# A change to a kernel

A Trainium2 kernel in raw Bass. Each change is traced through the code before it is run; then its result is given, and at the end why.

## The inputs

From the reference program:

~~~python
kernel_name = 'mk_adaln_d2_jaxref_r8_f4f94f'
~~~

The reference program's inputs, by name, type and shape:

~~~text
L0_attn_hidden_states: float32 [8, 512, 128]
L0_attn_Wq: float32 [128, 1024]
L0_attn_Wk: float32 [128, 256]
L0_attn_Wv: float32 [128, 256]
L0_attn_Wo: float32 [1024, 128]
L0_ffn_gate_w: float32 [8, 128]
L0_ffn_w1: float32 [8, 128, 512]
L0_ffn_w2: float32 [8, 512, 128]
L0_c: float32 [8, 128]
L0_wmod: float32 [128, 768]
L1_attn_w_q: float32 [128, 128]
L1_attn_w_k: float32 [128, 128]
L1_attn_w_v: float32 [128, 128]
L1_attn_w_o: float32 [128, 128]
L1_attn_rel_emb: float32 [65, 8]
L1_ffn_W1: float32 [8, 128, 512]
L1_ffn_b1: float32 [8, 512]
L1_ffn_W2: float32 [8, 512, 128]
L1_ffn_b2: float32 [8, 128]
L1_ffn_Wr: float32 [128, 8]
L1_ffn_br: float32 [8]
L1_c: float32 [8, 128]
L1_wmod: float32 [128, 768]
~~~

## The kernel

This version passes the check below. Parts that the changes do not touch are left out, as marked.

~~~python
from contextlib import ExitStack
import concourse.bass as bass
import numpy as np
from concourse import mybir
F32 = mybir.dt.float32
BF16 = mybir.dt.bfloat16
U32 = mybir.dt.uint32
ALU = mybir.AluOpType
ACT = mybir.ActivationFunctionType
AX = mybir.AxisListType
P = 128
B, S, D = 8, 512, 128
NT = S // P
BANK = 512
H0, KV0, HD0 = 16, 4, 64
# ... lines 16 to 18 left out
CH = 16
NCH = P // CH
GRP = 4
# ... lines 22 to 24 left out
HALF = 4
# ... lines 26 to 29 left out
KP = KV0 // 2
VW = KV0 * HD0
CW = 3 * P
NU = H0 // GRP * NT
MAX, BV, AUX, CTX = 4, 5, 6, 7
# ... lines 35 to 43 left out
QUAD = 32
QG = P // QUAD
QC = CH // QG
# ... lines 47 to 60 left out
        self.engine, self.seen = engine, {}
    def wait_ge(self, sem, value):
        if value > self.seen.get(sem.name, 0):
            self.engine.wait_ge(sem, value)
            self.seen[sem.name] = value
# ... lines 66 to 68 left out
    def mark(self, ins):
        self.n += 1
        ins.then_inc(self.sem, 1)
    def wait(self):
        self.waits.wait_ge(self.sem, self.n)
# ... lines 74 to 76 left out
        self.of = of
# ... lines 78 to 80 left out
class Order:
    def __init__(self, aux=0, pool=0):
        self.steps, self.aux, self.pool, self.count = [], aux, pool, {}
    def add(self, kind, aux=0, pool=0, **of):
        s = Step(kind, **of)
        s.aux, s.n = self.aux, self.count.get(kind, 0)
        self.aux += aux
        self.pool += pool
        s.pool = self.pool
        self.count[kind] = s.n + 1
        self.steps.append(s)
        return s
# ... lines 93 to 137 left out
def build(nc, t, out):
    ctx = ExitStack()
    with ctx:
        def sb(name, shape, dt=F32):
            return ctx.enter_context(nc.sbuf_tensor(name, shape, dt))
        def semaphore(name):
            return ctx.enter_context(nc.semaphore(name))
        psum = ctx.enter_context(nc.psum_tensor("psum", [P, 8, BANK], F32))
# ... lines 146 to 151 left out
        ident_bf = sb("ident_bf", [P, P], BF16)
        neg_ident = sb("neg_ident", [P, P], BF16)
        ones_bf = sb("ones_bf", [P, P], BF16)
        ones_col = sb("ones_col", [P, QUAD])
# ... lines 156 to 159 left out
        causal = sb("causal", [P, P], BF16)
# ... lines 161 to 164 left out
        prob = sb("prob", [P, 2, 4 * BANK])
        causal_f = prob[:, 0, 0:P]
        colmax = sb("colmax", [P, 2, BANK], BF16)
        rowmax = sb("rowmax", [P, 2, GRP], BF16)
        hT = sb("hT", [P, 2, S])
        rope_a = sb("rope_a", [P, 2, S])
        rope_b = sb("rope_b", [P, 2, S])
        raw = sb("raw", [P, 2, S])
# ... lines 173 to 185 left out
        def carve(shape, restart=False):
            if restart:
                Arena.at = 0
            n = int(np.prod(shape))
            a = arena[:, Arena.at:Arena.at + n]
            Arena.at += n
            assert Arena.at <= ARENA, Arena.at
            names = "abcd"[:len(shape)]
            if len(shape) == 1:
                return a
            return a.rearrange(f"p ({' '.join(names)}) -> p {' '.join(names)}",
                               **{k: v for k, v in zip(names, shape)})
# ... lines 198 to 202 left out
        wq = carve([D * H0 * HD0 // P])
        wk = carve([KP * P])
        wv = carve([KV0 * HD0])
        rope0 = carve([2, S])
        kq = ffw[:, :]
# ... lines 208 to 216 stand in the diff
        carve([B * NT, D], restart=True)
        hid0 = carve([2, FC, 4 * CAP])
        assert Arena.at <= attention_at
        Arena.at = attention_at
# ... lines 221 to 228 left out
        prob_rest = rope_a[:, 0, 0:NT * B * E].rearrange("p (n b e) -> p n b e", n=NT, b=B)
        parts = [a[:, :, :].rearrange("p a s -> p (a s)").bitcast(BF16)[:, 0:3 * S].rearrange("p (c s) -> p c s", c=3)
                 for a in (rope_b, raw)]
        tables_at = ARENA - TABLES1
        assert Arena.at <= tables_at
        Arena.at = tables_at
# ... lines 235 to 247 left out
        Arena.at = back_at
# ... lines 249 to 288 left out
        earlier = leave([P // 2]).bitcast(BF16)
# ... lines 290 to 297 left out
        more = lists[:, 0:E * TILES_OF].rearrange("p (e k) -> p e k", e=E)
# ... lines 299 to 308 left out
        Arena.at = H1 * S + S
        y_sum = carve([2, SLOTS // P, D])
        y_out = carve([SENT, SLOTS // P, D])
        both = carve([B, 2, NT, D])
        parts_dram = nc.dram_tensor("qk_parts", (B, 2, P, 3, S), BF16, kind="Internal").ap()
        q_dram = nc.dram_tensor("q_copies", (B, QUAD, H1, S), F32, kind="Internal").ap()
# ... lines 315 to 321 left out
            z = b % 2 if L else which == "f"
            return (tok, SC_A, SH_A, z) if which == "a" else (tok, SC_B, SH_B, z)
        def q_copy(b, a):
# ... lines 325 to 331 stand in the diff
            return psum[:, 2 * (n % 2):2 * (n % 2) + 2, :].rearrange("p k c -> p (k c)")
        def chunk(a, c):
            return a.rearrange("p (h q) -> p h q", q=P)[:, :, c * CH:(c + 1) * CH]
        def probs_of(i):
            r, at = PROB_AT[i]
            return prob1[r][:, at // BANK:at // BANK + i + 1, :]
        def block_probs(r, j, h):
            a = probs_of(r + 2)[:, j, h * P:(h + 1) * P]
            if j > r:
                return a.unsqueeze(1)
            first = probs_of(r)[:, j, h * P:(h + 1) * P]
            return bass.AP(first.tensor, first.offset, [list(a.ap[0]), [a.offset - first.offset, 2], [1, P]])
        def pair_probs(r, c, before, q):
            at = c * CH + q * QC
            if r < before:
                a = probs_of(r + 2)[:, r + 2 - before, at:at + QC]
                pair = [0, 2]
            else:
                a = probs_of(r)[:, r - before, at:at + QC]
                other = probs_of(r + 2)[:, r + 2 - before, at:at + QC]
                pair = [other.offset - a.offset, 2]
            return bass.AP(a.tensor, a.offset, [list(a.ap[0]), pair, [P, GRP], [1, QC]])
        band_values = psum[:, BV, 0:BANK // 2].rearrange("p (c w h j) -> p c w h j", c=NCH, w=2, h=GRP)
        def band_round(r, i):
            chunks = [(q, 2 * q + r, 0) for q in range(3)]
            if r < 2:
                chunks.append((3, 6 + r, 0))
            elif i:
                chunks.append((3, r - 2, 1))
            return chunks
# ... lines 362 to 372 stand in the diff
        turn_of, back1_of, hrow_of, rank_of, gains_of, fold_of = {}, {}, {}, {}, {}, {}
        bv_of, cm1_at, cm1_counts = {}, {}, {"v": 0, "a": 0}
        def finish_rotations():
# ... lines 376 to 382 stand in the diff
            if L:
                z = 0
            else:
# ... lines 386 to 389 left out
            s = add("project", aux=1, pool=1 if not L and b == 0 else 2, L=L, what=what, b=b, i=i, z=z,
                    prev=turned["last"][z])
            projected[L, what, b, i] = s
            turned["pending"].append(s)
        def tokens(L, which, b):
            tokened[L, which, b] = add("tokens", aux=1, L=L, which=which, b=b)
        def stat(L, which, b):
            st_of[L, which, b] = add("stat", pool=2, L=L, which=which, b=b)
# ... lines 398 to 426 left out
        def attention(order_of_units, first, side, late_side, end):
            st = units
            for b in range(B):
                for q, i, k0 in order_of_units:
                    units.append({"b": b, "q": q, "m": q // 2, "i": i, "k0": k0, "n": len(units)})
            def scores(u):
                add("scores", u=u)
# ... lines 434 to 442 stand in the diff
                f()
                finish_rotations()
            scores(st[0])
            add("maxima", u=st[0])
            scores(st[1])
            for n, u in enumerate(st):
                add("shift", u=u)
                add("exp", u=u)
                for f in side.get(n, []):
# ... lines 452 to 459 stand in the diff
                    add("values", u=st[n - 1])
                finish_rotations()
                if n:
# ... lines 463 to 469 stand in the diff
        def barrier():
            add("barrier")
        prepare_steps = [prepare0(b) for b in range(B)]
# ... lines 473 to 476 left out
        side, late_side = {}, {}
        for b in range(B):
            n = b * NU
            for k, step in (((1, K1), (2, Q0 + 4), (3, Q0 + 5), (5, Q0 + 6), (6, Q0 + 7)) if b else
                            ((0, Q0 + 2), (2, K1), (3, Q0 + 4), (4, Q0 + 5), (5, Q0 + 6), (6, Q0 + 7))):
# ... lines 482 to 488 stand in the diff
                for k, step in ((4, STAT), (5, CENTER), (8, V0), (11, Q0 + 1)):
                    late_side.setdefault(n + k, []).append(prepare_steps[b + 1][step])
            if b:
                out0, out1, out2, out3, tok, stat_f, center_f, norm_f, router = finish0(b - 1)
                for k, f in ((0, out0), (4, out1), (8, out2), (12, out3), (13, stat_f), (14, center_f), (15, norm_f)):
                    side.setdefault(n + k, []).append(f)
                for k, f in ((12, tok), (15, router)):
                    late_side.setdefault(n + k, []).append(f)
            if b == HALF + 1:
                for k, f in enumerate(select(0)):
                    late_side.setdefault(n + 4 * (k // 2) + k % 2, []).append(f)
# ... lines 500 to 503 left out
        order0 = [(q, i, k0) for q in range(2 * KP) for i, k0 in ((3, 0), (1, 4), (2, 0), (0, 4))]
        attention(order0, first, side, late_side, barrier)
        def split_prob(half):
            split_at[half] = add("split_prob", pool=2, half=half)
        def before_gather(b):
# ... lines 509 to 551 left out
        def keys_out(b, at=0):
            add("parts_out", what="key", b=b, at=at)
        def queries_out(b, at=0):
            add("parts_out", what="query", b=b, at=at)
        def copy_out(b, a, at=0):
            add("copy_out", b=b, a=a, at=at)
        def stack(what, b, r, at=0):
            add("stack", what=what, b=b, r=r, at=at)
        def qload(a, q, at=0):
# ... lines 561 to 691 left out
        late_side = {}
# ... lines 693 to 714 left out
        attention1(side, late_side)
# ... lines 716 to 723 left out
                  weights_f, scatter(1), scatter(2), tile(5), rank_f, place_f, row_f, scatter(3), scatter(4), tile(6),
                  send_f):
            f()
# ... lines 727 to 733 stand in the diff
                                   "d_router", "d_fill", "d_table2"))
        d_parts = {w: semaphore(f"d_parts_{w}") for w in ("key", "query")}
        d_qf = semaphore("d_qf")
        d_qx = [semaphore(f"d_qx{z}") for z in range(2)]
        d_stack = [{w: semaphore(f"d_stack_{w}{z}") for w in ("key", "query")} for z in range(2)]
        d_out = [semaphore(f"d_out{b}") for b in range(B)]
        d_sent = [semaphore(f"d_sent{z}") for z in range(2)]
        d_pack = [semaphore(f"d_pack{z}") for z in range(PACKS)]
        d_got = [semaphore(f"d_got{z}") for z in range(SENT)]
        d_y = [semaphore(f"d_y{z}") for z in range(SENT)]
        d_both = [semaphore(f"d_both{b}") for b in range(B)]
        tables_ready, row_ready, tiles_ready = (semaphore(n) for n in ("tables_ready", "row_ready", "tiles_ready"))
        turn2_full, got_ready, up2_full, hid2_done, down2_full, y2_drained, y2_ready, out_ready = (
            semaphore(n) for n in ("turn2_full", "got_ready", "up2_full", "hid2_done", "down2_full", "y2_drained",
                                   "y2_ready", "out_ready"))
        meet = semaphore("meet")
        mod_exp, silu_ready, mod_full, mod_ready, consts_ready = (
            semaphore(n) for n in ("mod_exp", "silu_ready", "mod_full", "mod_ready", "consts_ready"))
        aux_full, aux_drained, pool_done, dve_chain = (
# ... lines 753 to 759 stand in the diff
        colmax_ready = {"v": colmax_dve, "a": colmax_act}
        scored1, colmax1_dve, colmax1_act, max_full, max_done, shifted1, prob1_ready = (
            semaphore(n) for n in ("scored1", "colmax1_dve", "colmax1_act", "max_full", "max_done", "shifted1",
                                   "prob1_ready"))
        colmax1_ready = {"v": colmax1_dve, "a": colmax1_act}
        bv_full, bv_done, folded, ctx1_drained = (
            semaphore(n) for n in ("bv_full", "bv_done", "folded", "ctx1_drained"))
        r_shift, r_exp, router_done, e_shift, e_exp, rw_ready = (
            semaphore(n) for n in ("r_shift", "r_exp", "router_done", "e_shift", "e_exp", "rw_ready"))
        split_cast, parts_cast, onehot_ready, gathered, xin_done, gate_full, gate_done = (
            semaphore(n) for n in ("split_cast", "parts_cast", "onehot_ready", "gathered", "xin_done", "gate_full",
                                   "gate_done"))
        up_full, hid_done, down_full, y_done, slots_full, back_ready, backed, x1_ready = (
            semaphore(n) for n in ("up_full", "hid_done", "down_full", "y_done", "slots_full", "back_ready", "backed",
                                   "x1_ready"))
        band_ready, band_full, band_done, slots_chosen = (
            semaphore(n) for n in ("band_ready", "band_full", "band_done", "slots_chosen"))
# ... lines 777 to 784 left out
        with nc.Block() as block:
            @block.sync
            def _(sp):
# ... lines 788 to 794 left out
                sp.dma_start(causal_f, t["causal"]).then_inc(d_x, 16)
# ... lines 796 to 798 left out
                for e in range(E + 1):
                    sp.dma_start(sent_tiles[e * TILES_OF:(e + 1) * TILES_OF],
                                 t["empty"].unsqueeze(0).to_broadcast([TILES_OF, SLOTS, ROW])).then_inc(d_fill, 16)
                for s in order.steps:
# ... lines 803 to 821 left out
                    elif s.kind == "copy_out":
                        b, a = s["b"], s["a"]
                        w.wait_ge(scored1, s["at"])
                        w.wait_ge(pool_done, rotated[1, "query", b, 0].pool)
                        sp.dma_start(q_copy(b, a), q_copies[:, a, :]).then_inc(d_qf, 16)
                    elif s.kind == "parts_out":
                        b, what = s["b"], s["what"]
                        which = 0 if what == "key" else 1
                        w.wait_ge(scored1, s["at"])
                        w.wait_ge(pool_done, rotated[1, what, b, 0].pool)
                        sp.dma_start(parts_dram[b, which], part[:, which, :, :]).then_inc(d_parts[what], 16)
                    elif s.kind == "stack":
                        b, what, r = s["b"], s["what"], s["r"]
                        which, pp, stack = ((0, PARTS_K[r], k_st) if what == "key" else (1, PARTS_Q[r], q_st))
                        w.wait_ge(scored1, s["at"])
                        w.wait_ge(d_parts[what], 16 * (b + 1))
# ... lines 838 to 845 left out
                    elif s.kind == "qload":
# ... lines 847 to 852 left out
                        w.wait_ge(d_qf, 16 * QC * (b + 1))
                        sp.dma_start(qx[QUAD * q:QUAD * (q + 1), a % 2, :, q * P:(q + 1) * P],
                                     q_dram[b, :, GRP * g:GRP * (g + 1), q * P:(q + 1) * P]).then_inc(d_qx[a % 2], 16)
# ... lines 856 to 891 left out
            def _(pe):
                w = Waits(pe)
                def mm(o, lhsT, rhs, start, stop=True):
                    return pe.matmul(o, lhsT, rhs, start=start, stop=stop, skip_group_check=True)
# ... lines 896 to 931 left out
                for s in order.steps:
# ... lines 933 to 965 left out
                    elif k == "project":
# ... lines 967 to 969 left out
                        else:
                            weight = (wk if s["what"] == "key" else wq)[:, i * P:(i + 1) * P]
                        w.wait_ge(d_w1 if L else d_w0, W1 if L else W0)
                        w.wait_ge(aux_drained, max(s.aux, drained(normed_h[L, "a", b])))
                        mm(psum[:, AUX, :], weight, hT[:, b % 2 if L else 0, :], True).then_inc(aux_full, 1)
                    elif k == "value0":
                        w.wait_ge(aux_drained, max(s.aux, drained(normed_h[0, "a", s["b"]])))
                        for n in (2 * s["half"], 2 * s["half"] + 1):
                            ins = mm(psum[:, AUX, (n % 2) * 256:(n % 2 + 1) * 256], hT[:, 0, n * P:(n + 1) * P], wv,
                                     start=(n % 2 == 0))
                        ins.then_inc(aux_full, 1)
                    elif k == "scores":
                        u = s["u"]
                        b, q, m, i, n = (u[x] for x in ("b", "q", "m", "i", "n"))
                        z = b % 2
                        w.wait_ge(prob_ready, n - 1)
# ... lines 986 to 999 stand in the diff
                        by, value = cm_at[n]
                        w.wait_ge(colmax_ready[by], value)
                        w.wait_ge(ctx_drained, n - 2)
                        w.wait_ge(max0_done, n)
                        for h in range(GRP):
                            ins = mm(psum[:, CTX, h * P:(h + 1) * P], colmax[:, n % 2, h * P:(h + 1) * P],
                                     ident_bf[:, :], start=(h == 0))
                        ins.then_inc(max0_full, 1)
                    elif k == "shift":
                        u = s["u"]
                        i, n = u["i"], u["n"]
# ... lines 1011 to 1017 stand in the diff
                        u = s["u"]
                        b, m, i, n = (u[x] for x in ("b", "m", "i", "n"))
                        w.wait_ge(prob_ready, n + 1)
                        w.wait_ge(aux_drained, drained(value_of[b, 1]))
# ... lines 1022 to 1038 stand in the diff
                        b, g, i, h0, nh, n = (u[x] for x in ("b", "g", "i", "h0", "nh", "n"))
                        W = nh * P
                        r0 = 64 * (b % 2)
                        w.wait_ge(prob1_ready, n - 1)
                        w.wait_ge(d_stack[b % 2]["key"], stack_value(b))
                        w.wait_ge(d_stack[b % 2]["query"], stack_value(b))
                        mm(slot(n)[:, i * W:(i + 1) * W], ident_bf[:, :],
                           causal[:, :].unsqueeze(1).to_broadcast([P, nh, P]), True)
                        for j in range(i + 1):
                            for a in range(nh):
                                h = GRP * g + h0 + a
                                mm(slot(n)[:, j * W + a * P:j * W + (a + 1) * P],
                                   k_st[r0:r0 + ROWS, h, j * P:(j + 1) * P], q_st[r0:r0 + ROWS, h, i * P:(i + 1) * P],
                                   start=(j * W // BANK < i * W // BANK and j * W % BANK == 0 and a == 0))
# ... lines 1053 to 1072 left out
                    elif k == "shift1":
                        u = s["u"]
                        i, nh, n = u["i"], u["nh"], u["n"]
                        W = nh * P
                        w.wait_ge(max_done, n + 1)
                        for j in range(0, i + 1, BANK // W):
                            nj = min(BANK // W, i + 1 - j)
# ... lines 1080 to 1087 left out
                    elif k == "bv":
# ... lines 1089 to 1092 left out
                        for c in range(NCH // 2 * half, NCH // 2 * (half + 1)):
                            for before in range(2 if c < 2 else 1):
                                ws = slice(0, 2) if r or not before else slice(1, 2)
                                for q in range(QG):
                                    rows = slice(QUAD * q, QUAD * (q + 1))
# ... lines 1098 to 1122 left out
                    elif k == "out_proj":
                        b, i = s["b"], s["i"]
                        w.wait_ge(pool_done, late_of[b, 2 * KP - 1, i].pool)
# ... lines 1126 to 1135 left out
                    elif k == "sel_load":
                        half = s["half"]
                        rows = HALF * E
# ... lines 1139 to 1145 left out
                    elif k == "sel_transposed":
                        rows = HALF * E
# ... lines 1148 to 1206 left out
                    elif k == "slots":
                        r = s["r"]
                        rows = HALF * E
                        w.wait_ge(aux_drained, drained(sel_at[r // rows]))
# ... lines 1211 to 1213 left out
                        mm(psum[:, r % 4, :], ident_bf[0:rows, r % rows:r % rows + 1].to_broadcast([rows, P]),
                           pos_bf[:, r // rows, :], start=True).then_inc(slots_full, 1)
# ... lines 1216 to 1244 left out
                    elif k == "finish1":
                        w.wait_ge(aux_drained, max(s.aux, drained(back1_of[s["b"]])))
                        mm(psum[:, AUX, :], wo1, ctx1T, True).then_inc(aux_full, 1)
# ... lines 1248 to 1288 left out
            def _(act):
# ... lines 1290 to 1303 left out
                act.activation(mod_e[:, :, :], modc[:, :, :], ACT.Exp, scale=-1.0).then_inc(mod_exp, 1)
                for s in order.steps:
# ... lines 1306 to 1308 left out
                    elif k == "xload":
                        b = s["b"]
                        w.wait_ge(x_full, b + 1)
                        act.copy(xT[:, b * S:(b + 1) * S], psum[:, b % 4, :]).then_inc(x_loaded, 1)
                    elif k == "tokens":
# ... lines 1314 to 1317 left out
                        act.copy(tok, psum[:, AUX, :].rearrange("p (n d) -> p n d", n=NT)).then_inc(aux_drained, 1)
# ... lines 1319 to 1325 left out
                    elif k == "project":
# ... lines 1327 to 1330 left out
                        act.copy(raw[:, z, :], psum[:, AUX, :]).then_inc(aux_drained, 1)
                    elif k == "value0":
                        b, half = s["b"], s["half"]
                        w.wait_ge(aux_full, s.aux + 1)
                        if b >= 2:
                            w.wait_ge(ctx_full, (b - 1) * NU)
                        act.copy(v0[b % 2][:, 2 * half:2 * half + 2, :],
                                 psum[:, AUX, :].rearrange("p (n d) -> p n d", n=2)).then_inc(aux_drained, 1)
                    elif k == "scores" and s["u"]["i"] == 0:
                        u = s["u"]
# ... lines 1341 to 1353 stand in the diff
                        w.wait_ge(scored1, n + 1)
                        act.copy(colmax[:, n % 2, :], slot(n)[:, 0:BANK]).then_inc(colmax1_act, 1)
                    elif k == "exp1":
                        u = s["u"]
                        G, i, h0, nh, n = (u[x] for x in ("G", "i", "h0", "nh", "n"))
                        W = nh * P
# ... lines 1360 to 1364 left out
                        act.activation(probs_of(i)[:, :, h0 * P:(h0 + nh) * P],
                                       slot(n)[:, 0:(i + 1) * W].rearrange("p (j c) -> p j c", c=W), ACT.Exp,
                                       scale=HD1 ** -0.5).then_inc(prob1_ready, 1)
                    elif k == "drain1":
                        G = s["G"]
# ... lines 1370 to 1372 left out
                        act.copy(ctx_grp, psum[:, CTX, :]).then_inc(ctx1_drained, 1)
                    elif k == "values":
                        u = s["u"]
                        n = u["n"]
                        w.wait_ge(ctx_full, n + 1)
                        if n >= 2:
                            w.wait_ge(pool_done, late_at[n - 2].pool)
                        act.copy(ctx_sum[:, 0, n % 2, 0:CW], psum[:, CTX, 0:CW]).then_inc(ctx_drained, 1)
                    elif k == "back1":
                        w.wait_ge(aux_full, s.aux + 1)
                        act.copy(ctx1T, psum[:, AUX, :]).then_inc(aux_drained, 1)
                    elif k == "router0":
# ... lines 1385 to 1387 left out
                        act.copy(gexp[:, :, :], psum[:, AUX, 0:NT * E].rearrange("p (n e) -> p n e", n=NT)).then_inc(
                            aux_drained, 1)
                        w.wait_ge(r_shift, b + 1)
                        act.activation(gexp[:, :, :], gexp[:, :, :], ACT.Exp).then_inc(r_exp, 1)
                    elif k == "split_prob":
# ... lines 1393 to 1395 left out
                        act.copy(prob_parts[:, :, bs, :, 0], prob_tok[:, :, bs, :]).then_inc(split_cast, 1)
                        w.wait_ge(pool_done, s.pool - 1)
                        act.copy(prob_parts[:, :, bs, :, 1], prob_rest[:, :, bs, :]).then_inc(split_cast, 1)
                    elif k == "before_gather":
# ... lines 1400 to 1404 left out
                        act.copy(parts[z][:, 0, :], tok).then_inc(parts_cast, 1)
                        w.wait_ge(pool_done, s.pool - 1)
                        act.copy(parts[z][:, 1, :], tok).then_inc(parts_cast, 1)
# ... lines 1408 to 1420 left out
                    elif k == "chosen1":
                        w.wait_ge(e_shift, s["b"] + 1)
                        act.activation(ex, ex, ACT.Exp).then_inc(e_exp, 1)
# ... lines 1424 to 1447 left out
            def _(dve):
# ... lines 1449 to 1509 left out
                for s in order.steps:
# ... lines 1511 to 1523 left out
                    elif k == "mod_first":
# ... lines 1525 to 1527 left out
                        dve.tensor_scalar(mod[:, 0, SC_A, :], psum[:, CTX, n:n + B], 1.0, None, ALU.add).then_inc(
                            mod_ready, 1)
                    elif k == "mod_signs":
# ... lines 1531 to 1551 left out
                        dve.tensor_copy(causal[:, :], causal_f).then_inc(consts_ready, 1)
# ... lines 1553 to 1576 left out
                    elif k == "project" and not s["L"] and s["b"] == 0:
# ... lines 1578 to 1582 left out
                        dve.tensor_tensor(rope_a[:, z, :], raw[:, z, :], rope0[:, 0, :], ALU.mult).then_inc(rot_a, 1)
                    elif k == "rotated":
# ... lines 1585 to 1588 left out
                        dve.stream_shuffle(raw[:, z, :], rope_b[:, z, :], SWAP).then_inc(swapped, 1)
                        if s["L"] and s["what"] == "key":
                            w.wait_ge(swapped, s.n + 1)
                            w.wait_ge(pool_done, s["prev"].pool)
                            dve.scalar_tensor_tensor(rest, rope_a[:, z, :], rel0_col[:, 0:1], raw[:, z, :],
                                                     ALU.add, ALU.add).then_inc(key_rest, 1)
                    elif k == "scores":
                        u = s["u"]
                        i, n = u["i"], u["n"]
                        if i:
                            w.wait_ge(max0_full, n - 1)
                            w.wait_ge(scored, n + 1)
                            dve.tensor_reduce(colmax[:, n % 2, :], scores_of(u).rearrange("p j c -> p c j"),
                                              AX.X, ALU.max).then_inc(colmax_dve, 1)
                    elif k == "maxima":
                        n = s["u"]["n"]
                        w.wait_ge(max0_full, n + 1)
# ... lines 1606 to 1628 stand in the diff
                        dve.reciprocal(ctx_sum[:, 0, n % 2, 2 * P:CW], ctx_sum[:, 0, n % 2, 2 * P:CW]).then_inc(recip, 1)
                    elif k == "out_proj":
                        b, i = s["b"], s["i"]
                        cols = slice(b * S + i * P, b * S + (i + 1) * P)
# ... lines 1633 to 1635 left out
                    elif k == "router0":
# ... lines 1637 to 1640 left out
                        dve.tensor_tensor(gexp[:, :, :], gexp[:, :, :], gmax[:, :].unsqueeze(2).to_broadcast([P, NT, E]),
# ... lines 1642 to 1650 left out
                    elif k.startswith("sel_"):
                        half = s["half"]
                        rows = HALF * E
# ... lines 1654 to 1656 left out
                        if k == "sel_load":
                            if half:
                                w.wait_ge(ctx_full, UNITS)
                            w.wait_ge(aux_full, s.aux + 1)
                            dve.tensor_copy(pw, psum[0:rows, AUX, :])
                            dve.tensor_copy(work, psum[0:rows, AUX, :]).then_inc(aux_drained, 1)
# ... lines 1663 to 1697 left out
                        else:
                            w.wait_ge(aux_full, s.aux + 1)
                            dve.tensor_copy(posT[:, :, half * rows:(half + 1) * rows],
                                            psum[:, AUX, 0:NT * rows].rearrange("p (n r) -> p n r", n=NT)).then_inc(
# ... lines 1702 to 1763 left out
                    elif k == "scores1" and s["u"]["i"]:
                        u = s["u"]
                        i, n = u["i"], u["n"]
                        W = u["nh"] * P
# ... lines 1768 to 1772 left out
                    elif k == "maxima1":
                        u = s["u"]
                        n, nh = u["n"], u["nh"]
# ... lines 1776 to 1788 left out
                    elif k == "turn":
# ... lines 1790 to 1794 left out
                        dve.tensor_tensor(ctx_tok[:, :, GRP * g:GRP * (g + 1), :],
                                          psum[:, AUX, :].rearrange("p (n h c) -> p n h c", n=NT, h=GRP)[:, :, :, 0:HD1],
                                          ctx_recip.rearrange("p (n h) -> p n h", n=NT).unsqueeze(3).to_broadcast(
                                              [P, NT, GRP, HD1]), ALU.mult).then_inc(aux_drained, 1)
# ... lines 1799 to 1804 left out
                    elif k == "router1":
                        w.wait_ge(d_router, 48)
                        w.wait_ge(aux_full, s.aux + 1)
                        dve.tensor_tensor(sc, psum[:, AUX, 0:NT * E].rearrange("p (n e) -> p n e", n=NT),
                                          br_row.unsqueeze(1).to_broadcast([P, NT, E]), ALU.add).then_inc(aux_drained, 1)
# ... lines 1810 to 1824 left out
                    elif k == "chosen1":
# ... lines 1826 to 1831 left out
                        dve.tensor_tensor(ex, sc, top[:, :, 0:1].to_broadcast([P, NT, E]), ALU.subtract).then_inc(
                            e_shift, 1)
                    elif k == "weights1":
# ... lines 1835 to 1846 left out
                        dve.tensor_tensor(rw[b % 2], ex, ngt.unsqueeze(2).to_broadcast([P, NT, E]), ALU.mult).then_inc(
# ... lines 1848 to 1906 left out
                for b in range(B):
# ... lines 1908 to 1912 left out
                    chain.mark(dve.tensor_tensor(both[:, b, 0, :, :], both[:, b, 0, :, :],
                                                 gain[:, b, :].unsqueeze(1).to_broadcast([P, NT, D]), ALU.mult))
# ... lines 1915 to 1918 left out
            def _(pool):
# ... lines 1920 to 1923 left out
                def scatter(t2):
                    z = t2 % SENT
                    w.wait_ge(y2_ready, t2 + 1)
                    for h in range(SLOTS // P):
                        pool.indirect_dma_start(
                            y_dram, bass.IndirectOffsetOnAxis(ap=got[:, z, h, D:D + 1].bitcast(U32), axis=0),
# ... lines 1930 to 1946 stand in the diff
                        chain.mark(pool.tensor_scalar(moments[:, :, 1], moments[:, :, 1], EPS, None, ALU.add))
                        chain.wait()
                        chain.mark(pool.tensor_tensor(rstd[:, :], moments[:, :, 1], minus_half[:, :], ALU.pow))
                    elif k == "project":
# ... lines 1951 to 1954 left out
                        if s["L"] or s["b"]:
                            chain.wait()
                            chain.mark(pool.tensor_tensor(rope_a[:, z, :], raw[:, z, :], table[:, 0, :], ALU.mult))
                        chain.wait()
                        chain.mark(pool.tensor_tensor(rope_b[:, z, :], raw[:, z, :], table[:, 1, :], ALU.mult))
                    elif k == "rotated":
                        L, what, b, i, z = (s[x] for x in ("L", "what", "b", "i", "z"))
                        w.wait_ge(swapped, s.n + 1)
                        if L == 0:
                            if b == 0:
                                w.wait_ge(rot_a, s["of"].n + 1)
# ... lines 1966 to 1976 stand in the diff
                        else:
                            which = 0 if what == "key" else 1
                            if what == "key":
                                w.wait_ge(key_rest, b + 1)
                                whole = rest
                            else:
                                whole = qf
                                w.wait_ge(d_qf, 16 * QC * b)
                                w.wait_ge(d_w1, W1)
                                chain.wait()
                                chain.mark(pool.tensor_tensor(qf, rope_a[:, z, :], raw[:, z, :], ALU.add))
                                for a in range(QC):
                                    chain.wait()
                                    chain.mark(pool.tensor_tensor(
                                        q_copies[:, a, :].rearrange("p (t x j) -> p t x j", t=QG, j=QC),
                                        qf.rearrange("p (x t j) -> p t x j", t=QG, j=QC),
                                        own_copy[:, a, :].unsqueeze(1).unsqueeze(1).to_broadcast([P, QG, S // CH, QC]),
                                        ALU.mult))
                            w.wait_ge(d_parts[what], 16 * b)
# ... lines 1996 to 2057 left out
def kernel(**inputs):
# ... lines 2059 to 2061 left out
    rows = np.arange(H0 * HD0).reshape(KP, 2, 2, 2, 2, QUAD)
# ... lines 2063 to 2088 left out
~~~

## The check

Each version is built for the chip and then run in the instruction-level simulator with its race detector on. The run must end, and the outputs must be finite and agree with the reference within bounds. A version can fail by a data race, a semaphore race, a deadlock, NaN or inf, wrong values, a read of memory that it has not written, or a refusal by the build. The simulator fills memory that was never written with NaN and refuses most reads of bytes that still belong to an earlier tile.

## Change 1, to the kernel above

~~~diff
--- before.py
+++ after.py
@@ -208,9 +208,8 @@
         ctxT[0] = carve([PAIRS, S])
         qT = [carve([PAIRS, S]), kq[:, 0:PAIRS * S].rearrange("p (a s) -> p a s", a=PAIRS)]
         kq = kq[:, PAIRS * S:].rearrange("p (c r) -> p c r", c=4)
-        k_pad = [[carve([KP, S]), kq[:, par, 0:KP * S].rearrange("p (m s) -> p m s", m=KP)] for par in range(2)]
+        kT = [carve([KP, S]), kq[:, 0, 0:KP * S].rearrange("p (m s) -> p m s", m=KP)]
         v0 = [kq[:, 2 + z, :].rearrange("p (n d) -> p n d", n=NT) for z in range(2)]
-        prob_sum = carve([2, BANK])
         select_at = Arena.at
         assert select_at + 5 * S + 9 <= ARENA
         wmod = ctxT[1].rearrange("p a s -> p (a s)")[:, 0:12 * D].rearrange("p (a s) -> p a s", a=2)
@@ -325,7 +324,13 @@
             c = q_dram[b, HD1 * a:HD1 * (a + 1), :, :]
             return bass.AP(c.tensor, c.offset, [[S, H1], [H1 * S, HD1], [1, S]])
         def scores_of(u):
+            if u["i"] == 0:
+                return psum[:, u["k0"]:u["k0"] + 2, 0:2 * P]
             return psum[:, u["k0"]:u["k0"] + u["i"] + 1, :]
+        def head_scores(u, j, h, n=1):
+            if u["i"] == 0:
+                return scores_of(u)[:, h // 2, h % 2 * P:(h % 2 + n) * P]
+            return scores_of(u)[:, j, h * P:(h + n) * P]
         def prob_of(u):
             return prob[:, u["n"] % 2, 0:(u["i"] + 1) * BANK].rearrange("p (j c) -> p j c", c=BANK)
         def slot(n):
@@ -362,11 +367,11 @@
         def band_slice(c):
             e0 = BAND_E0 - CH * c if c < NCH else BAND_E0 - P - CH * (c - NCH)
             return band[:, e0:e0 + P]
-        order = Order(pool=3)
+        order = Order(pool=1)
         add = order.add
         st_of, centered, normed_h, tokened = {}, {}, {}, {}
         projected, rotated, value_of, out_of, routed, late_of, late_at = {}, {}, {}, {}, {}, {}, {}
-        cm_at, cm_counts, sum_of = {}, {"v": 0, "a": 0}, {}
+        cm_at, cm_counts = {}, {"v": 0, "a": 0}
         units = []
         turned = {"n": 0, "pending": [], "last": [None, None]}
         sel_at, split_at, parts_at, h1_made, value1_of, expanded, finished = {}, {}, {}, {}, {}, {}, {}
@@ -376,7 +381,7 @@
             while turned["pending"]:
                 p = turned["pending"].pop(0)
                 L, what, b, i, z = (p[k] for k in ("L", "what", "b", "i", "z"))
-                n_pool = (4 if what == "key" else 5 + QC) if L else (2 if what == "key" else 1)
+                n_pool = (4 if what == "key" else 5 + QC) if L else 1
                 s = add("rotated", pool=n_pool, L=L, what=what, b=b, i=i, z=z, of=p, prev=turned["last"][z])
                 rotated[L, what, b, i] = turned["last"][z] = s
         def project(L, what, b, i):
@@ -434,9 +439,6 @@
                 by = "v" if u["i"] else "a"
                 cm_counts[by] += 1
                 cm_at[u["n"]] = (by, cm_counts[by])
-            def sums(u):
-                if u["i"]:
-                    sum_of[u["n"]] = add("sums", u=u)
             def late(u):
                 late_of[u["b"], u["q"], u["i"]] = late_at[u["n"]] = add("late", pool=1, u=u)
             for f in first:
@@ -452,8 +454,6 @@
                     f()
                 if n + 1 < len(st):
                     add("maxima", u=st[n + 1])
-                if n:
-                    sums(st[n - 1])
                 if n + 2 < len(st):
                     scores(st[n + 2])
                 if n:
@@ -463,7 +463,6 @@
                     late(st[n - 1])
                 for f in late_side.get(n, []):
                     f()
-            sums(st[-1])
             add("values", u=st[-1])
             end()
             late(st[-1])
@@ -482,7 +481,6 @@
                 side.setdefault(n + k, []).append(prepare_steps[b][step])
             if b == 0:
                 late_side.setdefault(n, []).append(prepare_steps[b][Q0 + 3])
-                late_side.setdefault(n + 2, []).append(lambda: add("constant_parts", pool=2))
             if b + 1 < B:
                 for k, step in ((7, NORM), (9, V0 + 1), (10, K0), (11, Q0), (13, Q0 + 2), (14, Q0 + 3)):
                     side.setdefault(n + k, []).append(prepare_steps[b + 1][step])
@@ -727,7 +725,7 @@
         scattered = order.count["scatter"]
         UNITS = B * NU
         v_constants = [s for s in order.steps if s.kind == "v_constants"][0]
-        POOL_KINDS = ("constant_parts", "stat", "project", "rotated", "late", "split_prob", "before_gather",
+        POOL_KINDS = ("stat", "project", "rotated", "late", "split_prob", "before_gather",
                       "v_constants", "q_zero")
         d_ident, d_c, d_wmod, d_x0, d_x, d_w0, d_wo, d_ff0, d_w1, d_iota, d_router, d_fill, d_table2 = (
             semaphore(n) for n in ("d_ident", "d_c", "d_wmod", "d_x0", "d_x", "d_w0", "d_wo", "d_ff0", "d_w1", "d_iota",
@@ -753,7 +751,6 @@
             semaphore(n) for n in ("aux_full", "aux_drained", "pool_done", "dve_chain"))
         x_full, x_loaded, moments_ready, normed, rot_a, swapped, key_rest = (
             semaphore(n) for n in ("x_full", "x_loaded", "moments_ready", "normed", "rot_a", "swapped", "key_rest"))
-        summed = semaphore("summed")
         scored, colmax_dve, colmax_act, max0_full, max0_done, shifted, prob_ready, ctx_full, ctx_drained, recip = (
             semaphore(n) for n in ("scored", "colmax_dve", "colmax_act", "max0_full", "max0_done", "shifted",
                                    "prob_ready", "ctx_full", "ctx_drained", "recip"))
@@ -986,14 +983,19 @@
                         w.wait_ge(x_loaded, B)
                         w.wait_ge(pool_done, max(rotated[0, "query", b, 2 * q].pool, rotated[0, "query", b, 2 * q + 1].pool,
                                                  rotated[0, "key", b, m].pool))
-                        for j in range(i + 1):
+                        for k0 in range(i + 1):
                             for par in range(2):
-                                mm(scores_of(u)[:, j, 256 * par:256 * (par + 1)].rearrange("p (a q) -> p a q", a=2),
-                                   k_pad[par][z][:, m, j * P:(j + 1) * P],
-                                   qT[z][:, 2 * q:2 * q + 2, i * P:(i + 1) * P], start=(par == 0))
+                                j, rows = (k0 + par) % (i + 1), slice(HD0 * par, HD0 * (par + 1))
+                                mm(head_scores(u, j, 2 * par, 2).rearrange("p (a q) -> p a q", a=2),
+                                   kT[z][rows, m, j * P:(j + 1) * P],
+                                   qT[z][rows, 2 * q:2 * q + 2, i * P:(i + 1) * P],
+                                   start=(i == 0 or (par == 0) == (j == 0)))
                         w.wait_ge(consts_ready, 1)
-                        mm(scores_of(u)[:, i, :], ident_bf[:, :],
-                           causal[:, :].unsqueeze(1).to_broadcast([P, GRP, P]), False).then_inc(scored, 1)
+                        nh = GRP if i else 2
+                        for h in range(0, GRP, nh):
+                            ins = mm(head_scores(u, i, h, nh), ident_bf[:, :],
+                                     causal[:, :].unsqueeze(1).to_broadcast([P, nh, P]), False)
+                        ins.then_inc(scored, 1)
                     elif k == "maxima":
                         u = s["u"]
                         n = u["n"]
@@ -1011,7 +1013,7 @@
                         w.wait_ge(max0_done, n + 1)
                         for j in range(i + 1):
                             for h in range(GRP):
-                                ins = mm(scores_of(u)[:, j, h * P:(h + 1) * P],
+                                ins = mm(head_scores(u, j, h),
                                          rowmax[:, n % 2, h:h + 1].to_broadcast([P, P]), neg_ident[:, :], False)
                         ins.then_inc(shifted, 1)
                     elif k == "values":
@@ -1022,17 +1024,12 @@
                         w.wait_ge(ctx_drained, n)
                         w.wait_ge(max0_done, min(n + 3, UNITS))
                         for j in range(i + 1):
-                            for c in range(2):
+                            for c in range(3):
                                 for h in range(GRP):
                                     d0 = HD0 * (2 * m + h // 2) + QUAD * c
-                                    mm(psum[QUAD * h:QUAD * (h + 1), CTX, c * P:(c + 1) * P],
-                                       v0[b % 2][:, j, d0:d0 + QUAD], prob_of(u)[:, j, h * P:(h + 1) * P],
-                                       start=(j + c == 0))
-                        if i:
-                            w.wait_ge(summed, sum_of[n].n + 1)
-                        for h in range(GRP):
-                            ins = mm(psum[QUAD * h:QUAD * (h + 1), CTX, 2 * P:CW], ones_col[:, :],
-                                     (prob_sum[:, 0, :] if i else prob_of(u)[:, 0, :])[:, h * P:(h + 1) * P], start=False)
+                                    ins = mm(psum[QUAD * h:QUAD * (h + 1), CTX, c * P:(c + 1) * P],
+                                             v0[b % 2][:, j, d0:d0 + QUAD] if c < 2 else ones_col[:, :],
+                                             prob_of(u)[:, j, h * P:(h + 1) * P], start=(j + c == 0))
                         ins.then_inc(ctx_full, 1)
                     elif k == "scores1":
                         u = s["u"]
@@ -1341,13 +1338,15 @@
                         n = u["n"]
                         w.wait_ge(max0_full, n - 1)
                         w.wait_ge(scored, n + 1)
-                        act.copy(colmax[:, n % 2, :], scores_of(u)[:, 0, :]).then_inc(colmax_act, 1)
+                        act.copy(colmax[:, n % 2, :].rearrange("p (a c) -> p a c", a=2), scores_of(u)).then_inc(
+                            colmax_act, 1)
                     elif k == "exp":
                         u = s["u"]
                         n = u["n"]
                         w.wait_ge(ctx_full, n - 1)
                         w.wait_ge(shifted, n + 1)
-                        act.activation(prob_of(u), scores_of(u), ACT.Exp, scale=HD0 ** -0.5).then_inc(prob_ready, 1)
+                        probs = prob_of(u) if u["i"] else prob_of(u)[:, 0, :].rearrange("p (a c) -> p a c", a=2)
+                        act.activation(probs, scores_of(u), ACT.Exp, scale=HD0 ** -0.5).then_inc(prob_ready, 1)
                     elif k == "scores1" and s["u"]["i"] == 0:
                         n = s["u"]["n"]
                         w.wait_ge(max_full, n - 1)
@@ -1606,23 +1605,6 @@
                         w.wait_ge(shifted, n - 1)
                         dve.tensor_reduce(rowmax[:, n % 2, :], psum[:, CTX, :].rearrange("p (h k) -> p h k", h=GRP),
                                           AX.X, ALU.max).then_inc(max0_done, 1)
-                    elif k == "sums":
-                        u = s["u"]
-                        i, n = u["i"], u["n"]
-                        w.wait_ge(prob_ready, n + 1)
-                        w.wait_ge(ctx_full, n)
-                        if i == 3:
-                            chain.mark(dve.tensor_tensor(prob_sum, prob_of(u)[:, 0:2, :], prob_of(u)[:, 2:4, :], ALU.add))
-                            chain.wait()
-                            ins = dve.tensor_tensor(prob_sum[:, 0, :], prob_sum[:, 0, :], prob_sum[:, 1, :], ALU.add)
-                        elif i == 2:
-                            chain.mark(dve.tensor_tensor(prob_sum[:, 0, :], prob_of(u)[:, 0, :], prob_of(u)[:, 1, :],
-                                                         ALU.add))
-                            chain.wait()
-                            ins = dve.tensor_tensor(prob_sum[:, 0, :], prob_sum[:, 0, :], prob_of(u)[:, 2, :], ALU.add)
-                        else:
-                            ins = dve.tensor_tensor(prob_sum[:, 0, :], prob_of(u)[:, 0, :], prob_of(u)[:, 1, :], ALU.add)
-                        ins.then_inc(summed, 1)
                     elif k == "late":
                         n = s["u"]["n"]
                         w.wait_ge(ctx_drained, n + 1)
@@ -1930,17 +1912,10 @@
                             y_out[:, z, h, :], None, bounds_check=2 * B * S - 1, oob_is_err=False).then_inc(
                                 d_y[z], 16)
                 chain.mark(pool.memset(minus_half[:, :], -0.5))
-                for par in range(2):
-                    chain.wait()
-                    chain.mark(pool.memset(k_pad[par][0][HD0 * (1 - par):HD0 * (2 - par), :, :], 0.0))
                 for s in order.steps:
                     k = s.kind
                     if k == "barrier":
                         meet_all(pool, s)
-                    elif k == "constant_parts":
-                        for par in range(2):
-                            chain.wait()
-                            chain.mark(pool.memset(k_pad[par][1][HD0 * (1 - par):HD0 * (2 - par), :, :], 0.0))
                     elif k == "stat":
                         chain.wait()
                         w.wait_ge(moments_ready, s.n + 1)
@@ -1966,11 +1941,8 @@
                             if b >= 2:
                                 w.wait_ge(scored, (b - 1) * NU)
                             if what == "key":
-                                for par in range(2):
-                                    rows = slice(HD0 * par, HD0 * (par + 1))
-                                    chain.wait()
-                                    chain.mark(pool.tensor_tensor(k_pad[par][b % 2][rows, i, :], rope_a[rows, z, :],
-                                                                  raw[rows, z, :], ALU.add))
+                                chain.wait()
+                                chain.mark(pool.tensor_tensor(kT[b % 2][:, i, :], rope_a[:, z, :], raw[:, z, :], ALU.add))
                             else:
                                 chain.wait()
                                 chain.mark(pool.tensor_tensor(qT[b % 2][:, i, :], rope_a[:, z, :], raw[:, z, :], ALU.add))
~~~

### Trace

1. The diff in order.
   - Arena: `k_pad` (four padded copies) becomes `kT` (two); `prob_sum` goes; `select_at` drops.
   - `scores_of` gives an i=0 unit two banks, 256 columns each; `head_scores` is new.
   - `Order(pool=3)` becomes 1; a layer-0 key `rotated` counts 1 instead of 2; `sums` and `constant_parts` go, with semaphore `summed`.
   - PE `scores`: two K=64 matmuls per key block in rotated bank order, new start flags, split mask. `shift` uses `head_scores`. `values` computes denominators with `ones_col` per j.
   - ACT: i=0 `colmax` copy and `exp` take a [P,2,256] view.
   - DVE: the `sums` block is removed. Pool: memsets removed, and one full-height add per key.

2. Arena. `carve([KP, S])` is 2·512 = 1024 floats. Formerly two such carves plus 1024 for `prob_sum`; now one. `select_at` falls by 2048 floats, so `select_at + 5 * S + 9 <= ARENA` only loosens. In `kq` after the qT part, index 0 is `kT[1]`, index 1 is idle, and 2 and 3 remain `v0`, disjoint. The slices from `select_at` and most of their users are left out. The printed carves after it restart from 0, `attention_at` or fixed ends, so none of them moves with it.

3. Pool counts. Before the loop the marks are now one memset of `minus_half`, matching `Order(pool=1)`. `project` counts 1 for L=0, b=0, else 2; the code marks `rope_b` always and `rope_a` only if L or b. Layer-0 `rotated` for key marks one add, for query one add: `n_pool` = 1 for both. Layer 1 keeps 4 and 5+QC, unchanged. `constant_parts` with pool=2 disappears together with its two marks and its entry in `POOL_KINDS`. No wait on `pool_done` is left off by one.

4. Who writes kT before its first read? `pool.tensor_tensor(kT[b % 2][:, i, :], rope_a[:, z, :], raw[:, z, :], ALU.add)` fills 128 partitions and S columns of plane i; PE waits `rotated[0, "key", b, m].pool`. The zero halves are no longer needed, because matmuls read only rows 0:64 or 64:128. Reuse: at b=2 the pool waits `scored >= 16`, which is all units of batch 0; at b=7 it waits 96, all units through batch 5. That closes the overwrite hazard.

5. Contraction. Formerly `k_pad[0]` was nonzero in rows 0:64 and `k_pad[1]` in 64:128, against all rows of qT. Now `kT[z][rows]` and `qT[z][rows]` give the same sums. Both start at partition 0 or 64, legal row positions, and both are F32.

6. Start flags, i=3. The sequence (par, j) is (0,0), (1,1), (0,1), (1,2), (0,2), (1,3), (0,3), (1,0). Start holds when `(par == 0) == (j == 0)`: (0,0), (1,1), (1,2), (1,3). Each is the first in its bank. The seconds, (0,1), (0,2), (0,3), (1,0), find their columns' bits cleared and overwrite; by the Trainium skill's PSUM page a matmul without first_mm overwrites where the bit is clear. i=1: (0,0) start, (1,1) start, (0,1), (1,0). i=2 follows the same way. i=0: both start, in separate banks k0 and k0+1. No start erases a sibling's sums.

7. Mask. For i>0, `nh` = 4 and one matmul adds onto bank i, all 512 columns written. For i=0, `nh` = 2: h=0 hits bank 4 columns 0:256, h=2 hits bank 5 columns 0:256. Both add, and the last carries `scored`. In `shift`, `head_scores(u, j, h)` with n=1 selects bank h//2, columns (h%2)·128. The mapping agrees with the mask and the products.

8. Do different row tiles write one bank at once? The skill's PSUM page says two TensorE writes from different row tiles into one bank and quadrant can collide. The rotation sends neighbours (0,j) and (1,j+1) to different banks, and i=0 uses two banks. But (1,1) is followed directly by (0,1): row tile 64, then row tile 0, both into bank 1. Can they overlap? (0,1) uses the same row tile as (0,0), so it must follow (0,0), while (1,1) started slightly behind (0,0). The skill says matmuls start and complete in program order, which does not by itself exclude a short overlap at the tail. This stays a possible fault; no semaphore separates the pair. The data columns are disjoint and the queue is one engine's, so no byte is misordered.

9. Bank reuse. The units cycle (3,0), (1,4), (2,0), (0,4). Unit 3 now writes banks 4 and 5; the previous user, unit 1, also had 4 and 5. `prob_ready >= n-1 = 2` means exps of units 0 and 1 are done, closing it. Unit 5 writes 4 and 5 after `prob_ready >= 4`, so the exp of unit 3 has read both. Unit 2 uses banks 0 to 2. BV=5 appears in layer 1, beyond the barrier. AUX and CTX are 6 and 7.

10. ACT views. `scores_of(u)` is [P,2,256]; `colmax[:, n % 2, :]` as (a c) with a=2 is [P,2,256]; head h lands at h·128, as `maxima` reads it. `prob_of(u)[:, 0, :]` split the same way puts head h at h·128, which `values` reads. The shapes match.

11. Values. j=0: c=0 starts for h=0..3, each in its own quadrant of CTX, clearing that quadrant's bits over the bank. c=1 and c=2 overwrite; j>=1 accumulates. The denominator is `ones_col` (P×32, F32) against prob, the same operands as before, summed over j on PE. The last matmul (j=i, c=2, h=3) signals `ctx_full`. The `v0` slice is evaluated only for c<2.

12. Waits on other engines lost with `sums`: DVE's `prob_ready >= n+1` and `ctx_full >= n`. What leaned on them? `colmax` writes have `max0_full, n - 1` and `scored, n + 1`; `rowmax` has `shifted, n - 1`; `late` has `ctx_drained, n + 1`; `sel_load` half 1 has its own `ctx_full` wait. The exp overwriting prob waits `ctx_full >= n-1`, so the readers in `values` n-2 are finished. PE drops only `summed`. Each printed consumer keeps a direct wait.

13. Weighing. Counts, flags, shapes and waits agree. The riskiest new access is the row-tiled pair into one bank in consecutive instructions; the rotated `j` keeps adjacent starts of a pair in different banks, and in-order completion covers most of the rest. A collision report there is the main doubt, with the unprinted select slices second. A pass is the likelier outcome.

Verdict before the run: it passes the check (chance of passing: 77 in 100).

### Result

The version failed with a data race.

~~~text
PsumBankConflict: PSUM bank conflict (core 0): PE WRITE(psum) and the earlier PE WRITE(psum) both use PSUM bank 1, partitions 0-31, and nothing orders them: the earlier instruction is PE instruction #57 and engine PE is only synchronized with PE instructions through #55. PSUM collision: two Tensor Engine matmuls from different row tiles (stationary operands at SBUF partitions 64 and 0, tiling mode 64x128) write the same PSUM bank quadrant (partitions 0-127 and 0-127) without ordering. The PE array runs different row tiles of one tiling mode concurrently; on trn2 this is NRT error 1004 (PSUM_COLLISION) at 4 or more fp32 columns per matmul and silently wrong sums at 1-2 columns.
Prior Instruction I-1834 :  PE Matmult out=[dt.float32@psum_set+768:[[4096, 128], [1, 256]]] in=[dt.float32@arena_set+1767304:[[27360, 64], [512, 2], [1, 128]], dt.float32@arena_set+1771144:[[27360, 64], [1, 128]]] start_tensor_calc=True stop_tensor_calc=True tile_size=(64, 128) tile_position=(64, 0) 
Current Instruction I-1835 :  PE Matmult out=[dt.float32@psum_set+512:[[4096, 128], [1, 256]]] in=[dt.float32@arena_set+16264:[[27360, 64], [512, 2], [1, 128]], dt.float32@arena_set+20104:[[27360, 64], [1, 128]]] start_tensor_calc=False stop_tensor_calc=True tile_size=(64, 128) tile_position=(0, 0) 
~~~

## Trying a fix

Step 8 found this fault. PE #57 (I-1834) is (1,1): row tile 64, psum offset 768, bank 1. I-1835 is (0,1): row tile 0, offset 512, same bank. PE is synchronized only through #55, so here a completion wait or an explicit drain must separate a bank's two row tiles.

~~~diff
--- before.py
+++ after.py
@@ -752,4 +752,5 @@
         x_full, x_loaded, moments_ready, normed, rot_a, swapped, key_rest = (
             semaphore(n) for n in ("x_full", "x_loaded", "moments_ready", "normed", "rot_a", "swapped", "key_rest"))
+        tiled = semaphore("tiled")
         scored, colmax_dve, colmax_act, max0_full, max0_done, shifted, prob_ready, ctx_full, ctx_drained, recip = (
             semaphore(n) for n in ("scored", "colmax_dve", "colmax_act", "max0_full", "max0_done", "shifted",
@@ -984,11 +985,16 @@
                         w.wait_ge(pool_done, max(rotated[0, "query", b, 2 * q].pool, rotated[0, "query", b, 2 * q + 1].pool,
                                                  rotated[0, "key", b, m].pool))
-                        for k0 in range(i + 1):
-                            for par in range(2):
-                                j, rows = (k0 + par) % (i + 1), slice(HD0 * par, HD0 * (par + 1))
-                                mm(head_scores(u, j, 2 * par, 2).rearrange("p (a q) -> p a q", a=2),
-                                   kT[z][rows, m, j * P:(j + 1) * P],
-                                   qT[z][rows, 2 * q:2 * q + 2, i * P:(i + 1) * P],
-                                   start=(i == 0 or (par == 0) == (j == 0)))
+                        for lap in range(2):
+                            if i and lap:
+                                w.wait_ge(tiled, n + 1)
+                            for j in range(i + 1):
+                                par = (j + lap) % 2
+                                rows = slice(HD0 * par, HD0 * (par + 1))
+                                ins = mm(head_scores(u, j, 2 * par, 2).rearrange("p (a q) -> p a q", a=2),
+                                         kT[z][rows, m, j * P:(j + 1) * P],
+                                         qT[z][rows, 2 * q:2 * q + 2, i * P:(i + 1) * P],
+                                         start=(i == 0 or lap == 0))
+                            if lap == 0:
+                                ins.then_inc(tiled, 1)
                         w.wait_ge(consts_ready, 1)
                         nh = GRP if i else 2
~~~

Each lap gives a bank one row tile, and the second lap waits for the last matmul of the first, which completes after its predecessors. Lap 0 starts every bank; lap 1 fills cleared columns. For i=0 the banks differ, so no wait is needed. One increment per unit makes n+1 exact, and `tiled` takes the place of `summed`. The remaining risk is the full-height mask directly after 64-row tiles, or a later hidden fault; neither looks probable. Chance of passing: 85 in 100.

The patched version passed the check.

The pass confirms that, for i>0, the `tiled` wait orders a bank's two row tiles in every unit; the patched version was not run on a chip. It cures the fault and keeps the split, giving up overlap between laps. "Lap 0 starts every bank" is false for i=0, where lap 1 starts the second bank through `i == 0`. The full-height mask brought no report.

## Why change 1 failed

The Trainium skill's PSUM page decides it: different row tiles may not write one bank and quadrant at the same time, software must order them, and disjoint columns do not help. Before the change, the `k_pad` matmuls used all 128 rows, so there was only one row tile.

A chip is exposed too: each matmul writes 256 columns, and the skill page reports error 1004 at 4 or more. This exact staggered pair was not run on a chip.

The trace in hindsight. Step 8 had the exact pair and the PSUM rule, and then discounted them. It leaned on in-order completion and added "no byte is misordered", which answers a different question: the rule concerns simultaneous access to a bank and quadrant, not shared bytes. The Trainium skill's TensorE page describes row tiles running concurrently with starts about 4 ns apart, so program order is not mutual exclusion. Step 8's own remark that no semaphore separates the pair should have settled the forecast.

Step 13 repeated the slip: adjacent matmuls of one `k0` trip use different banks when i>0, but each trip's second bank is the next trip's first. Step 6 traced the flags correctly. Step 11's "the same operands as before" is true only for i=0: for i>0 the old code multiplied `ones_col` with `prob_sum`, which DVE had summed over j. That slip plays no part in the failure. The arena, pool count and bank reuse arithmetic in steps 2, 3 and 9 holds.

To carry over. When a change splits a full-row matmul into row tiles, list the issue order with bank and quadrant across loop trip boundaries, and treat two different row tiles of one tiling mode writing one bank and quadrant without a wait or an explicit drain between them as a failure, even with disjoint columns and in-order completion.
